# A change to a kernel

A Trainium2 kernel in raw Bass. Each change is traced through the code before it is run; then its result is given, and at the end why.

## The inputs

From the reference program:

~~~python
kernel_name = 'mk_gnn_resnorm_d2_gnn_r32_95b544'
~~~

The reference program's inputs, by name, type and shape:

~~~text
x: float32 [50000, 64]
src: int32 [100000]
dst: int32 [100000]
L0_gnn_gamma: float32 [64]
L0_gnn_beta: float32 [64]
L0_gnn_W1: float32 [128, 128]
L0_gnn_b1: float32 [128]
L0_gnn_W2: float32 [128, 64]
L0_gnn_b2: float32 [64]
L1_gnn_U: float32 [64, 64]
L1_gnn_V: float32 [64, 64]
~~~

## The kernel

This version passes the check below. Parts that the changes do not touch are left out, as marked.

~~~python
import concourse.bass as bass
from concourse import mybir
from contextlib import ExitStack
F32 = mybir.dt.float32
BF16 = mybir.dt.bfloat16
I32 = mybir.dt.int32
ALU = mybir.AluOpType
ACT = mybir.ActivationFunctionType
AX = mybir.AxisListType
N = 50000
E = 100000
C = 64
HID = 128
P = 128
EPS = 1e-5
S = 4
GE = S * P
U = 4
G = U * -(-E // (U * GE))
T = G * S
EP = G * GE
IDX_COLS = T + U * S
MW = P // 2 + 1
D = 4
DM = D * P
K = -(-(N // 2) // DM)
MP = K * DM
NP = 2 * MP
NEED = -(-(E - N + N - (K - 1) * 2 * DM + 2 * MW) // P)
NEED_STEP = 2 * DM // P
BODY_NODES = U * GE // (2 * DM)
NODES_FROM = -(-(NEED + S) // (U * S))
BODIES = G // U
NODES_HEAD = 3
Q_IN = BODY_NODES * (BODIES - NODES_FROM)
# ... lines 36 to 47 stand in the diff
    return not isinstance(g, int) or g >= 2
def gnn_kernel(nc, x, src_cols, dst_cols, dst_prev_cols, dst_next_cols, dst_rows, dst_prev_rows, dst_low,
               gamma, beta, W1, b1, W2, b2, U_t, V_t, out):
    y_dram = nc.dram_tensor("y_dram", [MP, 2 * C], F32, kind="Internal").ap()
    mask_dram = nc.dram_tensor("mask_dram", [2, EP], BF16, kind="Internal").ap()
    ctx = ExitStack()
    with ctx:
        def sb(name, shape, dt=F32):
            return ctx.enter_context(nc.sbuf_tensor(name, shape, dt))
        def sem(name):
            return ctx.enter_context(nc.semaphore(name))
        agg = sb("agg", [P, MP])
        ident = sb("ident", [P, P])
        ones = sb("ones", [P, P])
# ... lines 62 to 74 left out
        wh = sb("wh", [P, HID])
        w2 = sb("w2", [HID, C])
        b1c = sb("b1c", [P, 1])
        b1f = sb("b1f", [P, 1])
        b2c = sb("b2c", [P, 1])
        gam = sb("gam", [P, 1])
# ... lines 81 to 86 stand in the diff
        zero = sb("zero", [P, 1])
        idx = [sb(f"idx{h}", [P, 2 * S], I32) for h in range(2)]
        xx = [sb(f"xx{u}", [P, S, 2 * C]) for u in range(U)]
        xsxd = [sb(f"xsxd{u}", [P, GE]) for u in range(U)]
        masks = [sb(f"masks{u}", [P, GE], BF16) for u in range(U)]
        hid = [sb(f"hid{i}", [P, GE]) for i in range(2)]
        runmax = [sb(f"runmax{i}", [P, GE]) for i in range(2)]
        mrow = sb("mrow", [P, S, C])
        onehot = [sb(f"onehot{i}", [P, S, 2 * MW]) for i in range(2)]
# ... lines 96 to 102 stand in the diff
        std = sb("std", [P, 2, 2 * D])
        rstd = sb("rstd", [P, 2 * D])
        bank = [ctx.enter_context(nc.psum_tensor(f"bank{i}", [P, 512], F32)) for i in range(8)]
        ps_xt, ps_h, ps_m = bank[0], bank[1], bank[2]
        ps_bt = bank[3][:, :].rearrange("p (s c) -> p s c", s=S)
        ps_sel = bank[4][:, 0:S * MW].rearrange("p (s m) -> p s m", s=S)
# ... lines 109 to 115 stand in the diff
        s_edges = sem("edge_tables_loaded")
        s_weights = sem("weights_loaded")
        s_pool = sem("pool_constants")
        s_const = sem("dve_constants")
# ... lines 120 to 129 stand in the diff
        s_std = sem("std_ready")
        s_bias = sem("bias_product")
        s_wready = sem("layer0_weights_ready")
# ... lines 133 to 139 stand in the diff
        s_xs = sem("xs_copied")
        s_xd = sem("xd_scanned")
        s_h = sem("hidden_product")
        s_relu = sem("hidden_ready")
        s_m = sem("message_product")
        s_ms = sem("max_scanned")
        s_bt = sem("max_transposed")
        s_btc = sem("max_rows_copied")
        s_hot = sem("onehot_ready")
        s_sel = sem("windows_ready")
        s_add = sem("windows_added")
# ... lines 151 to 155 left out
        class NodeSems:
            def __init__(self, tag):
                self.loaded = [sem(f"{tag}_rows_loaded{i}") for i in range(2)]
                self.t = sem(f"{tag}_rows_transposed")
# ... lines 160 to 165 stand in the diff
                self.std = sem(f"{tag}_std")
                self.rstd = sem(f"{tag}_rstd")
                self.res = sem(f"{tag}_normed")
                self.clear = sem(f"{tag}_agg_cleared")
                self.stored = [sem(f"{tag}_stored{i}") for i in range(2)]
        class Step:
            def __init__(self, h, j):
                self.h, self.j = h, j
            def group(self, back):
                return self.h * 2 + (self.j - back)
            def slot(self, back):
                return (self.j - back) % 2
            def turns(self, back):
                return self.h + (self.j - back) // 2
        def node_steps_after(lag):
            return [Step(q // 2, q % 2) for q in range(Q_IN, K + 3 + lag)]
        n0, n1 = NodeSems("n0"), NodeSems("n1")
        x_flat = x.rearrange("(m r) c -> m (r c)", r=2)
        x_nodes = x_flat.rearrange("(k p j) c -> k p (j c)", p=P, j=D)
        y_nodes = y_dram.rearrange("(k p j) c -> k p (j c)", p=P, j=D)
        out_nodes = out.rearrange("(m r) c -> m (r c)", r=2).rearrange("(k p j) c -> k p (j c)", p=P, j=D)
# ... lines 187 to 194 stand in the diff
            for h in range(2):
                sp.dma_start(idx[h][:, :], src_cols[:, 2 * S * h:2 * S * (h + 1)]).then_inc(s_idx[h], 16)
# ... lines 197 to 211 stand in the diff
                sp.dma_start(idx[h][:, :],
                             src_cols[:, bass.ds(it * (U * S) + (U * S + 2 * S * h), 2 * S)]).then_inc(loaded[h], 16)
            def body0(it, reuse):
                for h in range(2):
                    for u in (2 * h, 2 * h + 1):
                        load_masks(it * U + u, u, reuse)
                    load_idx(it, h, s_gather, s_idx)
            def node_step(q, ns, src, dst, lag):
                if live(q.group(-1)):
                    if reused(q.group(-1)):
                        sp.wait_ge(ns.t, q.group(0))
                    node_load(q.group(-1), q.slot(-1), ns, src)
                if live(q.group(lag + 3)):
                    sp.wait_ge(ns.res, q.group(lag + 2))
                    sp.dma_start(dst[bass.ds(q.group(lag + 3) * -1 + (K - 1), 1), :, :].rearrange("k p c -> (k p) c"),
                                 res[q.slot(lag + 3)][:, :]).then_inc(ns.stored[q.slot(lag + 3)], 16)
            def node_load(g, i, ns, src):
                sp.dma_start(xt[i][:, :], src[bass.ds(g * -1 + (K - 1), 1), :, :].rearrange("k p c -> (k p) c")
                             ).then_inc(ns.loaded[i], 16)
            def all_stored(ns):
                for i in range(2):
                    sp.wait_ge(ns.stored[i], 16 * ((K + 1 - i) // 2))
            def nodes0(h, j):
                node_step(Step(h, j), n0, x_nodes, y_nodes, 0)
# ... lines 236 to 256 left out
            for h in range(2):
                sp.dma_start(idx[h][:, :], src_cols[:, 2 * S * h:2 * S * (h + 1)]).then_inc(s_idx1[h], 16)
# ... lines 259 to 270 left out
            for q in node_steps_after(1):
                node_step(q, n1, y_nodes, out_nodes, 1)
            all_stored(n1)
            for h in range(2):
                sp.wait_ge(s_idx[h], 16 * (BODIES + 1))
                sp.wait_ge(s_idx1[h], 16 * (BODIES + 1))
        @block.gpsimd
        def _(pool):
            pool.memset(ident[:, :], 0.0).then_inc(s_pool, 1)
            pool.memset(ones[:, :], 1.0).then_inc(s_pool, 1)
            pool.memset(zero[:, :], 0.0).then_inc(s_pool, 1)
# ... lines 282 to 285 left out
            pool.affine_select(out=ident[:, :], in_=ident[:, :], compare_op=ALU.not_equal, fill=1.0,
                               base=0, pattern=[[-1, P]], channel_multiplier=1).then_inc(s_pool, 1)
            def gather_group(it, u, table, loaded, gathered):
                h = u // 2
                if u % 2 == 0:
                    pool.wait_ge(loaded[h], it * 16 + 16)
                pool.sem_inc(s_clear, 1)
                for s in range(S):
                    col = (u % 2) * S + s
                    pool.indirect_dma_start(out=xx[u][:, s, 0:C], out_offset=None, in_=table,
                                            in_offset=bass.IndirectOffsetOnAxis(ap=idx[h][:, col:col + 1], axis=0),
# ... lines 297 to 302 stand in the diff
                    gather_group(it, u, x, s_idx, s_gather)
            for i in range(2):
                pool.wait_ge(n0.stored[i], 16 * ((K + 1 - i) // 2))
            for u in range(U):
                gather_group(0, u, y_rows, s_idx1, s_gather1)
            with pool.Fori(1, G // U) as it:
# ... lines 309 to 312 left out
        def _(act):
            for dst, s_ in ((dcol, dst_cols), (dprev, dst_prev_cols), (dnext, dst_next_cols)):
                act.dma_start(dst[:, :], s_).then_inc(s_edges, 16)
            act.dma_start(mb[:, :], dst_low.to_broadcast([P, T])).then_inc(s_edges, 16)
# ... lines 317 to 321 left out
            act.dma_start(w2[:, :], W2).then_inc(s_weights, 16)
            act.dma_start(b1c[:, :], b1).then_inc(s_weights, 16)
            for lo in (0, C):
                act.dma_start(b2c[lo:lo + C, :], b2).then_inc(s_weights, 16)
                act.dma_start(gam[lo:lo + C, :], gamma).then_inc(s_weights, 16)
                act.dma_start(bet[lo:lo + C, :], beta).then_inc(s_weights, 16)
            act.wait_ge(s_pool, 7)
            for lo in (0, C):
                act.dma_start(bdu[lo:lo + C, lo:lo + C], U_t).then_inc(s_wu, 16)
                act.dma_start(bdv[lo:lo + C, lo:lo + C], V_t).then_inc(s_wu, 16)
            act.wait_ge(s_tab, 3)
            act.dma_start(mask_dram[0:1, :].rearrange("a (p n) -> (a p) n", p=P), carry_row[:, :]
# ... lines 334 to 428 stand in the diff
                for j in range(2):
                    nodes1(it - NODES_FROM, j)
            with act.Fori(NODES_FROM + NODES_HEAD, BODIES) as it:
                for j in range(2):
                    nodes1(it - NODES_FROM, j)
            for q in node_steps_after(1):
                node_step(q, n1, 1)
        @block.vector
        def _(dve):
            dve.memset(epsc[:, :], EPS).then_inc(s_const, 1)
            for t in runmax:
                dve.memset(t[C:P, :], 0.0).then_inc(s_const, 1)
            dve.wait_ge(s_pool, 7)
            dve.tensor_copy(iota_p, iota_i[:, :]).then_inc(s_const, 1)
            dve.memset(cmat[:, :], 0.0).then_inc(s_const, 1)
            dve.wait_ge(s_const, 5)
            for lo in (0, C):
                dve.memset(cmat[lo:lo + C, lo:lo + C], -1.0 / C).then_inc(s_const, 1)
            dve.wait_ge(s_const, 7)
            dve.tensor_tensor(cmat[:, :], cmat[:, :], ident[:, :], ALU.add).then_inc(s_const, 1)
# ... lines 449 to 452 left out
            dve.tensor_scalar(reset_row[:, :], carry_row[:, :], 1.0, BIG, ALU.subtract, ALU.mult
# ... lines 454 to 460 left out
            dve.wait_ge(s_tab, 5)
            dve.tensor_tensor(rel[:, :], dcol[:, :], mb2[:, :], ALU.subtract).then_inc(s_tab, 1)
            dve.tensor_tensor(rel_end[:, :], dcol[:, :], dnext[:, :], ALU.is_equal).then_inc(s_tab, 1)
            dve.wait_ge(s_tab, 8)
# ... lines 465 to 511 stand in the diff
                    skip_runtime_bounds_check_because="half of a node's number, from a table clamped at zero")
                return starts
            def add_windows(g, ps, ready, added):
                starts = window_starts(g)
                dve.wait_ge(ready, g + 1)
                for s in range(S):
                    w = agg[:, bass.ds(starts[s], MW)]
                    if s:
                        dve.wait_ge(added, g * S + s)
                    dve.tensor_tensor(w, w, ps[:, s, :], ALU.add).then_inc(added, 1)
            def build_onehot(g, i, table, ready):
                dve.tensor_tensor(onehot[i][:, :, :],
# ... lines 524 to 573 stand in the diff
                                      rstd[:, :].unsqueeze(2).to_broadcast([P, 2 * D, C]), ALU.mult
                                      ).then_inc(ns.res, 1)
# ... lines 576 to 610 stand in the diff
                    if reuse:
                        dve.wait_ge(s_sel1, g - 1)
                    build_onehot(g, u % 2, rel, s_hot1)
                if add:
                    if not first_add:
                        dve.wait_ge(s_add1, (g - 1) * S)
                    add_windows(g - 1, ps_win[(u - 1) % 2], s_sel1, s_add1)
            def body1(it, nodes):
                for u in range(U):
                    step1(it * U + u, u, True, True, True)
                    if u % 2:
                        nodes(it - NODES_FROM, u // 2)
            for g in range(U):
                step1(g, g, True, g >= 1, g >= 2, g == 1)
            with dve.Fori(1, NODES_FROM) as it:
                body1(it, no_nodes)
            for it in range(NODES_FROM, NODES_FROM + NODES_HEAD):
                body1(it, nodes1)
            with dve.Fori(NODES_FROM + NODES_HEAD, BODIES) as it:
# ... lines 630 to 697 stand in the diff
                    for r in range(2):
                        last = pe.matmul(ps[r * C:(r + 1) * C, s, :], rows(s), hot[:, s, r * MW:(r + 1) * MW],
                                         start=True, stop=True)
# ... lines 701 to 724 stand in the diff
                              start=False, stop=True).then_inc(ns.uv, 1)
# ... lines 726 to 733 stand in the diff
            def nodes0(h, j):
                node_step(Step(h, j), n0, 0)
            def nodes1(h, j):
                node_step(Step(h, j), n1, 1)
            def no_nodes(h, j):
# ... lines 739 to 757 stand in the diff
                pe.wait_ge(s_gather1[u], it * (S * 16) + S * 16)
                pe.wait_ge(s_hot1, g + 1)
                if reuse:
                    pe.wait_ge(s_add1, (g - 1) * S)
                windows(lambda s: xx[u][:, s, 0:C], onehot[u % 2], ps_win[u % 2], s_sel1)
            def body1(it, nodes):
                for u in range(U):
                    step1(it * U + u, u, it, True)
                    if u % 2 == 0:
                        nodes(it - NODES_FROM, u // 2)
            for g in range(U):
                step1(g, g, 0, g >= 2)
            with pe.Fori(1, NODES_FROM) as it:
                body1(it, no_nodes)
            pe.wait_ge(s_wu, 64)
            for it in range(NODES_FROM, NODES_FROM + NODES_HEAD):
                body1(it, nodes1)
            with pe.Fori(NODES_FROM + NODES_HEAD, BODIES) as it:
                body1(it, nodes1)
            for q in node_steps_after(1):
                node_step(q, n1, 1)
def kernel(x, src, dst, L0_gnn_gamma, L0_gnn_beta, L0_gnn_W1, L0_gnn_b1, L0_gnn_W2, L0_gnn_b2, L1_gnn_U, L1_gnn_V):
# ... lines 780 to 818 left out
~~~

## The check

Each version is built for the chip and then run in the instruction-level simulator with its race detector on. The run must end, and the outputs must be finite and agree with the reference within bounds. A version can fail by a data race, a semaphore race, a deadlock, NaN or inf, wrong values, a read of memory that it has not written, or a refusal by the build. The simulator fills memory that was never written with NaN and refuses most reads of bytes that still belong to an earlier tile. The race detector takes semaphore waits and drains, with what follows from them, as order. Queue order serves between TensorE's matmuls and transposes, except in the row-tile case below; on another engine it does not order a compute instruction's write after an earlier compute instruction's read, whatever the distance. It also counts as data races, when nothing orders them, two engines on one PSUM bank and 32-partition quadrant, reads included; two matmuls from different row tiles of one tiling mode into one bank and quadrant; and two Pool instructions in which different Q7 cores both read or both write the same 16 partitions, the cores being counted from each operand's start partition. A wait on an engine's compute instruction covers its earlier compute instructions. Most reads of SBUF or PSUM bytes last written under another tensor's name are refused, padding included.

## Change 1, to the kernel above

~~~diff
--- before.py
+++ after.py
@@ -36,12 +36,14 @@
 assert BODY_NODES == 2 and NEED + NEED_STEP * (K - 1) <= T
 XR = N // P
 XT = N - XR * P
-XC = 5
+XC = 3
 XRC = XR // XC
-XB = 6
-XN = XRC // XB
-assert XC * XRC == XR and XB * XN == XRC
+XH = XRC // 2
+SG = 2 * XC
+assert XC * XRC == XR and 2 * XH == XRC and XRC <= 512
 BIG = 3.0e38
+def past(n):
+    return not isinstance(n, int) or n > 0
 def live(g):
     return not isinstance(g, int) or 0 <= g < K
 def reused(g):
@@ -81,6 +83,9 @@
         bet = sb("bet", [P, 1])
         bdu = sb("bdu", [P, P])
         bdv = sb("bdv", [P, P])
+        x_tail = sb("x_tail", [XT, C])
+        bn = sb("bn", [P, C, XC, 6])
+        dev = sb("dev", [P, C * SG])
         statrow = sb("statrow", [P, 2, 2, C])
         cols = sb("cols", [P, 8])
         epsc = sb("epsc", [P, 1])
@@ -96,7 +101,8 @@
         cmat = sb("cmat", [P, P])
         xt = [sb(f"xt{i}", [P, DM]) for i in range(2)]
         in_t = [sb(f"in_t{i}", [P, DM]) for i in range(2)]
-        act_t = [sb(f"act_t{i}", [P, DM]) for i in range(2)]
+        act_t = sb("act_t", [P, DM])
+        res_t = sb("res_t", [P, DM])
         sq = sb("sq", [P, DM])
         res = [sb(f"res{i}", [P, DM]) for i in range(2)]
         ssq = sb("ssq", [P, 2, 2 * D])
@@ -109,7 +115,7 @@
         iota_p = bank[4][:, 320:320 + 2 * MW]
         ps_in = bank[5]
         ps_cen = bank[6:8]
-        ps_sum, ps_ssq, ps_mean, ps_cols = bank[0], bank[1], bank[2][:, 0:C], bank[3]
+        ps_sum, ps_ssq, ps_cols = bank[0], bank[1], bank[3]
         ps_win = [b[:, 0:S * MW].rearrange("p (s m) -> p s m", s=S) for b in bank[0:2]]
         ps_uv = bank[2]
         s_xl = [sem(f"x_loaded{c}") for c in range(XC + 1)]
@@ -120,10 +126,9 @@
         s_wu = sem("weights_uv_loaded")
         s_tab = sem("tables_step")
         s_maskrows = sem("mask_rows_stored")
-        s_sum = sem("x_summed")
-        s_mean = sem("mean_ready")
-        s_cen = sem("x_centred")
-        s_sq = sem("x_squared")
+        s_bn = sem("load_statistics")
+        s_sum = sem("means_summed")
+        s_dev = sem("deviations")
         s_ssq = sem("squares_summed")
         s_st = sem("statistics_step")
         s_colp = sem("statistics_columns")
@@ -133,7 +138,8 @@
         s_aggz = sem("agg_zeroed")
         s_idx = [sem(f"idx_loaded{h}") for h in range(2)]
         s_gather = [sem(f"gathered{u}") for u in range(U)]
-        s_mask = [sem(f"masks_loaded{u}") for u in range(U)]
+        s_carry = [sem(f"carry_masks_loaded{u}") for u in range(U)]
+        s_reset = [sem(f"reset_masks_loaded{u}") for u in range(U)]
         s_clear = sem("gather_slots_clear")
         s_pre = sem("loop_rows_marked")
         s_t = sem("x_transposed")
@@ -160,6 +166,7 @@
                 self.copy = sem(f"{tag}_rows_copied")
                 self.uv = sem(f"{tag}_uv_product")
                 self.act = sem(f"{tag}_relu")
+                self.sum = sem(f"{tag}_residual")
                 self.cen = sem(f"{tag}_centred")
                 self.sq = sem(f"{tag}_squared")
                 self.ssq = sem(f"{tag}_squares_summed")
@@ -187,8 +194,12 @@
         y_rows = y_dram.rearrange("m (r c) -> (m r) c", r=2)
         x_stat = x[0:XR * P, :].rearrange("(p n) c -> p (n c)", p=P)
         xs_view = agg[:, 0:XR * C]
-        x_tail = agg[0:XT, XR * C:XR * C + C]
-        last0, last1 = G + 3, G + 1
+        def bn_field(n):
+            return bn[:, :, :, :].rearrange("p c l (e q) -> p (c l e) q", e=2)[:, :, n]
+        DEPTH = 5
+        HEAD = 2
+        def stages(g):
+            return [q for q in range(DEPTH + 1) if 0 <= g - q < G]
         block = ctx.enter_context(nc.Block())
         @block.sync
         def _(sp):
@@ -197,15 +208,15 @@
             for c in range(XC):
                 sp.dma_start(xs_view[:, c * XRC * C:(c + 1) * XRC * C],
                              x_stat[:, c * XRC * C:(c + 1) * XRC * C]).then_inc(s_xl[c], 16)
-            sp.dma_start(x_tail, x[XR * P:N, :]).then_inc(s_xl[XC], 16)
+            sp.dma_start(x_tail[:, :], x[XR * P:N, :]).then_inc(s_xl[XC], 16)
             sp.wait_ge(s_maskrows, 32)
             def load_masks(g, u, reuse):
-                if reuse:
-                    sp.wait_ge(s_ms, g - U + 1)
-                for row, lo in ((1, 0), (0, C)):
+                for row, lo, loaded, scanned in ((0, C, s_carry, s_xd), (1, 0, s_reset, s_ms)):
+                    if reuse:
+                        sp.wait_ge(scanned, g - U + 1)
                     sp.dma_start(masks[u][lo:lo + C, :],
                                  mask_dram[row:row + 1, bass.ds(g * GE, GE)].to_broadcast([C, GE])
-                                 ).then_inc(s_mask[u], 16)
+                                 ).then_inc(loaded[u], 16)
             def load_idx(it, h, gathered, loaded):
                 for u in (2 * h, 2 * h + 1):
                     sp.wait_ge(gathered[u], it * S * 16 + S * 16)
@@ -297,6 +308,10 @@
                                             ).then_inc(gathered[u], 16)
             for u in range(U):
                 gather_group(0, u, x, s_idx, s_gather)
+            pool.memset(agg[:, XR * C:MP], 0.0).then_inc(s_aggz, 1)
+            for c in range(XC):
+                pool.wait_ge(s_bn, (c + 1) * C)
+                pool.memset(agg[:, c * XRC * C:(c + 1) * XRC * C], 0.0).then_inc(s_aggz, 1)
             with pool.Fori(1, G // U) as it:
                 for u in range(U):
                     pool.wait_ge(s_t, it * U + (u - U + 1))
@@ -334,95 +349,90 @@
                           ).then_inc(s_maskrows, 16)
             act.dma_start(mask_dram[1:2, :].rearrange("a (p n) -> (a p) n", p=P), reset_row[:, :]
                           ).then_inc(s_maskrows, 16)
-            for c in range(XC):
-                act.wait_ge(s_cen, c + 1)
-                v = xs_view[:, c * XRC * C:(c + 1) * XRC * C]
-                act.activation(v, v, ACT.Square).then_inc(s_sq, 1)
-            act.wait_ge(s_cen, XC + 1)
-            act.activation(x_tail, x_tail, ACT.Square).then_inc(s_sq, 1)
-            act.wait_ge(s_st, 6)
+            act.wait_ge(s_st, 7)
             act.activation(cols[:, 2:3], cols[:, 1:2], ACT.Sqrt, bias=epsc[:, :]).then_inc(s_std, 1)
-            def mark(g, it, u, reuse):
+            def mark(g, it, u):
                 act.wait_ge(s_gather[u], it * (S * 16) + S * 16)
-                if reuse:
+                if past(g - U + 1):
                     act.wait_ge(s_t, g - U + 1)
                 for s in range(S):
                     last = act.activation(xx[u][:, s, C:2 * C], xx[u][:, s, 0:C], ACT.Copy,
                                           scale=first[:, bass.ds(g * S + s, 1)])
                 last.then_inc(s_pre, 1)
-            def step(g, it, u, stages, reuse):
-                if 1 in stages:
+            def step(g, it, u, has):
+                if 1 in has:
                     a, ua = g - 1, (u - 1) % U
                     act.wait_ge(s_t, a + 1)
-                    if reuse:
+                    if past(a - U + 2):
                         act.wait_ge(s_h, a - U + 2)
                     act.copy(xsxd[ua][0:C, :], ps_xt[0:C, :]).then_inc(s_xs, 1)
-                if 2 in stages:
+                if 2 in has:
                     b, i = g - 2, u % 2
                     act.wait_ge(s_h, b + 1)
-                    if reuse:
+                    if past(b - 1):
                         act.wait_ge(s_m, b - 1)
                     act.activation(hid[i][:, :], ps_h[:, :], ACT.Relu, bias=b1f[:, :]).then_inc(s_relu, 1)
-                if 3 in stages:
-                    d = g - 3
+                if 4 in has:
+                    d = g - 4
                     act.wait_ge(s_bt, d + 1)
-                    if reuse:
+                    if past(d):
                         act.wait_ge(s_sel, d)
                     act.copy(mrow[:, :, :], ps_bt[:, :, 0:C]).then_inc(s_btc, 1)
-                if 0 in stages:
-                    mark(g, it, u, reuse)
+                if 0 in has:
+                    mark(g, it, u)
             act.wait_ge(s_tab, 6)
-            mark(0, 0, 0, False)
+            mark(0, 0, 0)
             act.wait_ge(s_wready, 1)
-            for g in range(1, U):
-                step(g, 0, g, [q for q in range(4) if g >= q], False)
+            for g in range(1, HEAD * U):
+                step(g, g // U, g % U, stages(g))
             def node_step(q, ns, lag):
                 back = lag + 1
+                if not lag and live(q.group(1)):
+                    act.wait_ge(ns.act, q.group(0))
                 if live(q.group(back + 1)):
                     act.wait_ge(ns.ssq, q.group(back))
                     i = q.slot(back + 1)
-                    if reused(q.group(back + 1)):
+                    if past(q.group(back + 2)):
                         act.wait_ge(ns.rstd, q.group(back + 2))
                     act.activation(std[:, i, :], ssq[:, i, :], ACT.Sqrt, bias=epsc[:, :], scale=1.0 / C
                                    ).then_inc(ns.std, 1)
-                if live(q.group(lag)):
-                    r, i = q.group(lag), q.slot(lag)
-                    if reused(r):
-                        act.wait_ge(ns.cen, q.group(lag + 1))
-                    if lag:
-                        act.wait_ge(ns.uv, q.group(lag - 1))
-                        act.activation(act_t[i][:, :], ps_uv[:, :], ACT.Relu).then_inc(ns.act, 1)
-                    else:
-                        act.wait_ge(s_add, r * NEED_STEP + NEED)
-                        act.activation(act_t[i][:, :], agg[:, bass.ds(r * -DM + (K - 1) * DM, DM)], ACT.Relu,
-                                       bias=b2c[:, :]).then_inc(ns.act, 1)
-                if live(q.group(0)):
+                if not lag and live(q.group(1)):
+                    act.copy(agg[:, bass.ds(q.group(1) * -DM + (K - 1) * DM, DM)],
+                             zero[:, :].to_broadcast([P, DM])).then_inc(ns.clear, 1)
+                if not lag and live(q.group(0)):
+                    r = q.group(0)
+                    if past(r):
+                        act.wait_ge(ns.sum, r)
+                    act.wait_ge(s_add, r * NEED_STEP + NEED)
+                    act.activation(act_t[:, :], agg[:, bass.ds(r * -DM + (K - 1) * DM, DM)], ACT.Relu,
+                                   bias=b2c[:, :]).then_inc(ns.act, 1)
+                if lag and live(q.group(0)):
                     act.wait_ge(ns.t, q.group(-1))
-                    if reused(q.group(0)):
-                        act.wait_ge(ns.cen, q.group(1))
+                    if past(q.group(1)):
+                        act.wait_ge(ns.sum, q.group(1))
                     act.copy(in_t[q.slot(0)][:, :], ps_in[:, :]).then_inc(ns.copy, 1)
                 if live(q.group(back)):
                     act.wait_ge(ns.cen, q.group(back - 1))
-                    if not isinstance(q.h, int) or q.group(back) >= 1:
+                    if past(q.group(back)):
                         act.wait_ge(ns.ssq, q.group(back))
                     act.activation(sq[:, :], ps_cen[q.slot(back)][:, :], ACT.Square).then_inc(ns.sq, 1)
             def body0(it, nodes):
                 for u in range(U):
-                    step(it * U + u, it, u, range(4), True)
+                    step(it * U + u, it, u, range(DEPTH + 1))
                     if u % 2:
                         nodes(it - NODES_FROM, u // 2)
             def nodes0(h, j):
                 node_step(Step(h, j), n0, 0)
             def nodes1(h, j):
                 node_step(Step(h, j), n1, 1)
-            with act.Fori(1, NODES_FROM) as it:
+            with act.Fori(HEAD, NODES_FROM) as it:
                 body0(it, lambda h, j: None)
             for it in range(NODES_FROM, NODES_FROM + NODES_HEAD):
                 body0(it, nodes0)
             with act.Fori(NODES_FROM + NODES_HEAD, BODIES) as it:
                 body0(it, nodes0)
-            for g in range(G, last0):
-                step(g, None, g % U, [q for q in range(1, 4) if g - q < G], True)
+            for g in range(G, G + DEPTH):
+                step(g, g // U, g % U, stages(g))
             for q in node_steps_after(0):
                 node_step(q, n0, 0)
             for it in range(NODES_FROM, NODES_FROM + NODES_HEAD):
@@ -465,47 +475,62 @@
             dve.scalar_tensor_tensor(out=rel_end[:, :], in0=rel_end[:, :], scalar=-1000.0, in1=rel[:, :],
                                      op0=ALU.mult, op1=ALU.add).then_inc(s_tab, 1)
             dve.wait_ge(s_tab, 9)
-            def slots(b):
-                return b[:, 0:XB * C].rearrange("p (r c) -> p c r", c=C)
+            for c in range(XC):
+                dve.wait_ge(s_xl[c], 16)
+                v = xs_view[:, c * XRC * C:(c + 1) * XRC * C].rearrange("p (n c) -> p c n", c=C)
+                with dve.Fori(0, C // 8) as f:
+                    for k in range(8):
+                        dve.bn_stats(bn[:, bass.ds(f * 8 + k, 1), c, :].rearrange("p o q -> p (o q)"),
+                                     v[:, bass.ds(f * 8 + k, 1), :].rearrange("p o n -> p (o n)")).then_inc(s_bn, 1)
             dve.wait_ge(s_sum, 1)
-            dve.tensor_reduce(statrow[:, 0, 0, :], slots(ps_sum), AX.X, ALU.add).then_inc(s_st, 1)
+            dve.tensor_reduce(statrow[:, 0, 1, :], ps_sum[:, 0:C * SG].rearrange("p (c g) -> p c g", g=SG), AX.X,
+                              ALU.add).then_inc(s_st, 1)
             dve.wait_ge(s_st, 1)
-            for h in range(2):
-                dve.tensor_scalar(statrow[:, 0, 1 - h, :], statrow[:, 0, 0, :], 1.0 / N, None, ALU.mult
-                                  ).then_inc(s_st, 1)
-                dve.wait_ge(s_st, 2 + h)
-            dve.tensor_copy(ps_mean, statrow[:, 0, 0, :]).then_inc(s_mean, 1)
-            dve.wait_ge(s_mean, 1)
-            for c in range(XC):
-                v = xs_view[:, c * XRC * C:(c + 1) * XRC * C].rearrange("p (n c) -> p n c", c=C)
-                dve.tensor_tensor(v, v, ps_mean.unsqueeze(1).to_broadcast([P, XRC, C]), ALU.subtract
-                                  ).then_inc(s_cen, 1)
-            dve.tensor_tensor(x_tail, x_tail, ps_mean[0:XT, :], ALU.subtract).then_inc(s_cen, 1)
+            dve.scalar_tensor_tensor(out=statrow[:, 0, 0, :], in0=statrow[:, 0, 1, :], scalar=float(XH),
+                                     in1=ps_sum[:, C * SG:C * SG + C], op0=ALU.mult, op1=ALU.add).then_inc(s_st, 1)
+            dve.wait_ge(s_st, 2)
+            dve.tensor_scalar(statrow[:, 0, 1, :], statrow[:, 0, 0, :], 1.0 / N, None, ALU.mult).then_inc(s_st, 1)
+            dve.wait_ge(s_st, 3)
+            dve.tensor_copy(statrow[:, 0, 0, :], statrow[:, 0, 1, :])
+            mean = statrow[:, 0, 1, :]
+            dve.tensor_tensor(dev[:, :].rearrange("p (c g) -> p c g", g=SG),
+                              bn_field(1).rearrange("p (c g) -> p c g", g=SG),
+                              mean.unsqueeze(2).to_broadcast([P, C, SG]), ALU.subtract).then_inc(s_dev, 1)
+            dve.tensor_tensor(x_tail[:, :], x_tail[:, :], mean[0:XT, :], ALU.subtract).then_inc(s_dev, 1)
+            dve.wait_ge(s_dev, 2)
+            dve.tensor_tensor(dev[:, :], dev[:, :], dev[:, :], ALU.mult).then_inc(s_dev, 1)
+            dve.tensor_tensor(x_tail[:, :], x_tail[:, :], x_tail[:, :], ALU.mult).then_inc(s_dev, 1)
+            dve.wait_ge(s_dev, 4)
+            dve.scalar_tensor_tensor(out=dev[:, :], in0=dev[:, :], scalar=float(XH), in1=bn_field(2), op0=ALU.mult,
+                                     op1=ALU.add).then_inc(s_dev, 1)
             dve.wait_ge(s_ssq, 1)
-            dve.tensor_reduce(statrow[:, 1, 0, :], slots(ps_ssq), AX.X, ALU.add).then_inc(s_st, 1)
+            dve.tensor_reduce(statrow[:, 1, 1, :], ps_ssq[:, 0:C * SG].rearrange("p (c g) -> p c g", g=SG), AX.X,
+                              ALU.add).then_inc(s_st, 1)
             dve.wait_ge(s_st, 4)
-            dve.tensor_scalar(statrow[:, 1, 1, :], statrow[:, 1, 0, :], 1.0, None, ALU.mult).then_inc(s_st, 1)
-            dve.memset(agg[:, :], 0.0).then_inc(s_aggz, 1)
+            dve.tensor_tensor(statrow[:, 1, 0, :], statrow[:, 1, 1, :], ps_ssq[:, C * SG:C * SG + C], ALU.add
+                              ).then_inc(s_st, 1)
+            dve.wait_ge(s_st, 5)
+            dve.tensor_copy(statrow[:, 1, 1, :], statrow[:, 1, 0, :]).then_inc(s_st, 1)
             dve.wait_ge(s_colp, 1)
             dve.tensor_scalar(cols[:, 0:1], ps_cols[:, 0:1], 1.0, None, ALU.mult)
             dve.tensor_scalar(cols[:, 1:2], ps_cols[:, 1:2], 1.0 / N, None, ALU.mult).then_inc(s_st, 1)
             dve.wait_ge(s_std, 1)
             dve.reciprocal(cols[:, 3:4], cols[:, 2:3]).then_inc(s_st, 1)
-            dve.wait_ge(s_st, 7)
+            dve.wait_ge(s_st, 8)
             dve.wait_ge(s_weights, 16 * 11)
             dve.tensor_tensor(cols[:, 4:5], cols[:, 3:4], gam[:, :], ALU.mult).then_inc(s_st, 1)
             dve.tensor_tensor(wh[C:P, :], wa[C:P, :], wb[C:P, :], ALU.subtract).then_inc(s_st, 1)
-            dve.wait_ge(s_st, 9)
+            dve.wait_ge(s_st, 10)
             dve.tensor_tensor(cols[:, 5:6], cols[:, 0:1], cols[:, 4:5], ALU.mult).then_inc(s_st, 1)
-            dve.wait_ge(s_st, 10)
+            dve.wait_ge(s_st, 11)
             dve.tensor_tensor(cols[:, 6:7], bet[:, :], cols[:, 5:6], ALU.subtract).then_inc(s_st, 1)
             dve.tensor_scalar(wh[0:C, :], wb[0:C, :], cols[0:C, 4:5], None, ALU.mult)
             dve.tensor_scalar(wh[C:P, :], wh[C:P, :], cols[C:P, 4:5], None, ALU.mult).then_inc(s_st, 1)
             dve.wait_ge(s_bias, 1)
             dve.tensor_tensor(b1f[:, :], ps_cols[:, 2:3], b1c[:, :], ALU.add).then_inc(s_st, 1)
-            dve.wait_ge(s_st, 13)
-            dve.wait_ge(s_aggz, 1)
+            dve.wait_ge(s_st, 14)
             dve.memset(cols[:, 7:8], 0.0).then_inc(s_wready, 1)
+            dve.wait_ge(s_aggz, XC + 1)
             def window_starts(g):
                 _, starts = nc.values_load_multi_w_load_instructions(
                     mb[0:1, bass.ds(g * S, S)], engines=[mybir.EngineType.DVE], min_val=0, max_val=N // 2 - 1,
@@ -524,50 +549,68 @@
                                   iota_p.unsqueeze(1).to_broadcast([P, S, 2 * MW]),
                                   table[:, bass.ds(g * S, S)].unsqueeze(2).to_broadcast([P, S, 2 * MW]),
                                   ALU.is_equal).then_inc(ready, 1)
-            def step(g, it, u, stages, reuse, first_a=False, first_b=False, first_d=False):
-                if 1 in stages:
+            def step(g, it, u, has):
+                if 1 in has:
                     a, ua = g - 1, (u - 1) % U
-                    ita = it if u else it - 1
                     dve.wait_ge(s_t, a + 1)
-                    dve.wait_ge(s_mask[ua], ita * 32 + 32)
-                    if reuse:
+                    dve.wait_ge(s_carry[ua], (it if u >= 1 else it - 1) * 16 + 16)
+                    if past(a - U + 2):
                         dve.wait_ge(s_h, a - U + 2)
-                    if not first_a:
+                    start = 0.0
+                    if past(a):
                         dve.wait_ge(s_xd, a)
-                    dve.tensor_tensor_scan(
-                        xsxd[ua][C:P, :], masks[ua][C:P, :], ps_xt[C:P, :],
-                        0.0 if first_a else xsxd[(ua - 1) % U][C:P, GE - 1:GE], ALU.mult, ALU.add).then_inc(s_xd, 1)
-                if 3 in stages:
-                    d = g - 3
-                    if reuse:
+                        start = xsxd[(ua - 1) % U][C:P, GE - 1:GE]
+                    dve.tensor_tensor_scan(xsxd[ua][C:P, :], masks[ua][C:P, :], ps_xt[C:P, :], start,
+                                           ALU.mult, ALU.add).then_inc(s_xd, 1)
+                if 5 in has:
+                    d = g - 5
+                    if past(d):
                         dve.wait_ge(s_sel, d)
                     build_onehot(d, 0, rel_end, s_hot)
-                if 2 in stages:
-                    b, i = g - 2, u % 2
-                    dve.wait_ge(s_m, b + 1)
-                    if reuse:
-                        dve.wait_ge(s_bt, b - 1)
-                    if not first_b:
-                        dve.wait_ge(s_ms, b)
-                    dve.tensor_tensor_scan(
-                        runmax[i][0:C, :], masks[(u - 2) % U][0:C, :], ps_m[0:C, :],
-                        0.0 if first_b else runmax[1 - i][0:C, GE - 1:GE], ALU.add, ALU.max).then_inc(s_ms, 1)
-                if 3 in stages:
-                    if not first_d:
+                if 3 in has:
+                    c, i, uc = g - 3, (u - 3) % 2, (u - 3) % U
+                    dve.wait_ge(s_m, c + 1)
+                    dve.wait_ge(s_reset[uc], (it if u >= 3 else it - 1) * 16 + 16)
+                    if past(c - 1):
+                        dve.wait_ge(s_bt, c - 1)
+                    start = 0.0
+                    if past(c):
+                        dve.wait_ge(s_ms, c)
+                        start = runmax[1 - i][0:C, GE - 1:GE]
+                    dve.tensor_tensor_scan(runmax[i][0:C, :], masks[uc][0:C, :], ps_m[0:C, :], start,
+                                           ALU.add, ALU.max).then_inc(s_ms, 1)
+                if 5 in has:
+                    if past(d):
                         dve.wait_ge(s_add, d * S)
                     add_windows(d, ps_sel, s_sel, s_add)
-            for g in range(1, U):
-                step(g, 0, g, [q for q in range(1, 4) if g >= q], False, g == 1, g == 2, g == 3)
-            def node_step(q, ns, lag, clear):
+            for g in range(1, HEAD * U):
+                step(g, g // U, g % U, stages(g))
+            def node_step(q, ns, lag):
                 back = lag + 1
+                if live(q.group(lag)):
+                    r = q.group(lag)
+                    if past(r):
+                        dve.wait_ge(ns.cen, r)
+                    if lag:
+                        dve.wait_ge(ns.uv, q.group(lag - 1))
+                        dve.scalar_tensor_tensor(out=res_t[:, :], in0=ps_uv[:, :], scalar=0.0,
+                                                 in1=in_t[q.slot(lag)][:, :], op0=ALU.max, op1=ALU.add
+                                                 ).then_inc(ns.sum, 1)
+                    else:
+                        dve.wait_ge(ns.t, q.group(-1))
+                        dve.wait_ge(ns.act, q.group(-1))
+                        dve.tensor_tensor(res_t[:, :].rearrange("q (j p) -> q j p", j=D),
+                                          ps_in[:, :].rearrange("q (j p) -> q j p", j=D),
+                                          act_t[:, :].rearrange("q (p j) -> q j p", j=D), ALU.add
+                                          ).then_inc(ns.sum, 1)
                 if live(q.group(back + 1)):
                     i = q.slot(back + 1)
                     dve.wait_ge(ns.std, q.group(back))
-                    if not isinstance(q.h, int) or q.group(back + 1) >= 1:
+                    if past(q.group(back + 1)):
                         dve.wait_ge(ns.res, q.group(back + 1))
                     dve.reciprocal(rstd[:, :], std[:, i, :]).then_inc(ns.rstd, 1)
                     dve.wait_ge(ns.rstd, q.group(back))
-                    if reused(q.group(back + 1)):
+                    if past(q.turns(back + 1)):
                         dve.wait_ge(ns.stored[i], q.turns(back + 1) * 16)
                     dve.tensor_tensor(res[i][:, :].rearrange("p (r c) -> p r c", c=C),
                                       ps_cen[i][:, :].rearrange("p (r c) -> p r c", c=C),
@@ -576,35 +619,31 @@
                 if live(q.group(back)):
                     i = q.slot(back)
                     dve.wait_ge(ns.sq, q.group(back - 1))
-                    if reused(q.group(back)):
+                    if past(q.group(back + 1)):
                         dve.wait_ge(ns.std, q.group(back + 1))
                     dve.tensor_reduce(ssq[:, i, :], sq[:, :].rearrange("p (r c) -> p r c", c=C), AX.X, ALU.add
                                       ).then_inc(ns.ssq, 1)
-                if clear and live(q.group(1)):
-                    dve.wait_ge(ns.act, q.group(0))
-                    dve.tensor_copy(agg[:, bass.ds(q.group(1) * -DM + (K - 1) * DM, DM)],
-                                    zero[:, :].to_broadcast([P, DM])).then_inc(ns.clear, 1)
             def nodes0(h, j):
-                node_step(Step(h, j), n0, 0, True)
+                node_step(Step(h, j), n0, 0)
             def nodes1(h, j):
-                node_step(Step(h, j), n1, 1, False)
+                node_step(Step(h, j), n1, 1)
             def no_nodes(h, j):
                 pass
             def body0(it, nodes):
                 for u in range(U):
-                    step(it * U + u, it, u, range(1, 4), True)
+                    step(it * U + u, it, u, range(DEPTH + 1))
                     if u % 2:
                         nodes(it - NODES_FROM, u // 2)
-            with dve.Fori(1, NODES_FROM) as it:
+            with dve.Fori(HEAD, NODES_FROM) as it:
                 body0(it, no_nodes)
             for it in range(NODES_FROM, NODES_FROM + NODES_HEAD):
                 body0(it, nodes0)
             with dve.Fori(NODES_FROM + NODES_HEAD, BODIES) as it:
                 body0(it, nodes0)
-            for g in range(G, last0):
-                step(g, g // U, g % U, [q for q in range(1, 4) if g - q < G], True)
+            for g in range(G, G + DEPTH):
+                step(g, g // U, g % U, stages(g))
             for q in node_steps_after(0):
-                node_step(q, n0, 0, True)
+                node_step(q, n0, 0)
             dve.wait_ge(n0.clear, K)
             def step1(g, u, build, add, reuse, first_add=False):
                 if build:
@@ -630,68 +669,65 @@
                 body1(it, nodes1)
             step1(G, 0, False, True, True)
             for q in node_steps_after(1):
-                node_step(q, n1, 1, False)
+                node_step(q, n1, 1)
         @block.tensor
         def _(pe):
             pe.wait_ge(s_pool, 7)
-            def sum_rows(ps, ready, done):
-                w = XB * C
-                for c in range(XC):
-                    ready(c)
-                    v = xs_view[:, c * XRC * C:(c + 1) * XRC * C]
-                    pe.matmul(ps[:, 0:w], ones[:, :], v[:, 0:w], start=(c == 0), stop=False)
-                    with pe.Fori(1, XN) as n:
-                        pe.matmul(ps[:, 0:w], ones[:, :], xs_view[:, bass.ds(n * w + c * XRC * C, w)],
-                                  start=False, stop=False)
-                ready(XC)
-                pe.matmul(ps[:, 0:C], ones[0:XT, :], x_tail, start=False, stop=True).then_inc(done, 1)
-            sum_rows(ps_sum, lambda c: pe.wait_ge(s_xl[c], 16), s_sum)
-            sum_rows(ps_ssq, lambda c: pe.wait_ge(s_sq, c + 1), s_ssq)
-            pe.wait_ge(s_st, 5)
+            pe.wait_ge(s_bn, XC * C)
+            pe.matmul(ps_sum[:, 0:C * SG], ones[:, :], bn_field(1), start=True, stop=True)
+            pe.wait_ge(s_xl[XC], 16)
+            pe.matmul(ps_sum[:, C * SG:C * SG + C], ones[0:XT, :], x_tail[:, :], start=True, stop=True
+                      ).then_inc(s_sum, 1)
+            pe.wait_ge(s_dev, 5)
+            pe.matmul(ps_ssq[:, 0:C * SG], ones[:, :], dev[:, :], start=True, stop=True)
+            pe.matmul(ps_ssq[:, C * SG:C * SG + C], ones[0:XT, :], x_tail[:, :], start=True, stop=True
+                      ).then_inc(s_ssq, 1)
+            pe.wait_ge(s_st, 6)
             for q in range(2):
                 last = pe.matmul(ps_cols[:, q:q + 1], statrow[0:1, q, :, :].rearrange("p a c -> p (a c)"),
                                  ones[0:1, 0:1], start=True, stop=True)
             last.then_inc(s_colp, 1)
-            pe.wait_ge(s_st, 12)
+            pe.wait_ge(s_st, 13)
             pe.matmul(ps_cols[:, 2:3], wa[C:P, :], cols[C:P, 6:7], start=True, stop=True).then_inc(s_bias, 1)
             pe.wait_ge(s_wready, 1)
             pe.wait_ge(s_const, 8)
-            def step(g, u, stages, reuse, it=None):
-                if 1 in stages:
+            def step(g, u, has):
+                if 1 in has:
                     a, ua = g - 1, (u - 1) % U
                     pe.wait_ge(s_pre, a + 1)
-                    if reuse:
+                    if past(a):
                         pe.wait_ge(s_xs, a)
                         pe.wait_ge(s_xd, a)
                     for s in range(S):
                         last = pe.transpose(ps_xt[:, s * P:(s + 1) * P], xx[ua][:, s, :], ident[:, :])
                     last.then_inc(s_t, 1)
-                if 2 in stages:
+                if 2 in has:
                     b, i = g - 2, u % 2
                     pe.wait_ge(s_xs, b + 1)
                     pe.wait_ge(s_xd, b + 1)
-                    if reuse:
+                    if past(b):
                         pe.wait_ge(s_relu, b)
-                    pe.matmul(ps_h[:, :], wh[:, :], xsxd[(u - 2) % U][:, :], start=True, stop=True
-                              ).then_inc(s_h, 1)
-                if 3 in stages:
-                    d, j = g - 3, (u - 3) % 2
+                    pe.matmul(ps_h[:, :], wh[:, :], xsxd[(u - 2) % U][:, :], start=True, stop=True).then_inc(s_h, 1)
+                if 3 in has:
+                    c, i = g - 3, (u - 3) % 2
+                    pe.wait_ge(s_relu, c + 1)
+                    if past(c):
+                        pe.wait_ge(s_ms, c)
+                    pe.matmul(ps_m[0:C, :], w2[:, :], hid[i][:, :], start=True, stop=True).then_inc(s_m, 1)
+                if 4 in has:
+                    d, i = g - 4, u % 2
                     pe.wait_ge(s_ms, d + 1)
-                    if reuse:
+                    if past(d):
                         pe.wait_ge(s_btc, d)
                     for s in range(S):
-                        last = pe.transpose(ps_bt[:, s, :], runmax[j][:, s * P:(s + 1) * P], ident[:, :])
+                        last = pe.transpose(ps_bt[:, s, :], runmax[i][:, s * P:(s + 1) * P], ident[:, :])
                     last.then_inc(s_bt, 1)
-                if 2 in stages:
-                    pe.wait_ge(s_relu, b + 1)
-                    if reuse:
-                        pe.wait_ge(s_ms, b)
-                    pe.matmul(ps_m[0:C, :], w2[:, :], hid[i][:, :], start=True, stop=True).then_inc(s_m, 1)
-                if 3 in stages:
-                    pe.wait_ge(s_btc, d + 1)
-                    pe.wait_ge(s_hot, d + 1)
-                    if reuse:
-                        pe.wait_ge(s_add, d * S)
+                if 5 in has:
+                    e = g - 5
+                    pe.wait_ge(s_btc, e + 1)
+                    pe.wait_ge(s_hot, e + 1)
+                    if past(e * S):
+                        pe.wait_ge(s_add, e * S)
                     windows(lambda s: mrow[:, s, :], onehot[0], ps_sel, s_sel)
             def windows(rows, hot, ps, done):
                 for s in range(S):
@@ -701,24 +737,20 @@
                 last.then_inc(done, 1)
             def node_step(q, ns, lag):
                 if live(q.group(lag + 1)):
-                    e, i = q.group(lag + 1), q.slot(lag + 1)
-                    pe.wait_ge(ns.copy, q.group(lag))
-                    pe.wait_ge(ns.act, q.group(lag))
-                    if reused(e):
+                    i = q.slot(lag + 1)
+                    pe.wait_ge(ns.sum, q.group(lag))
+                    if past(q.group(lag + 2)):
                         pe.wait_ge(ns.res, q.group(lag + 2))
                     for j in range(D):
-                        a = (act_t[i][:, :].rearrange("q (j p) -> q j p", j=D) if lag else
-                             act_t[i][:, :].rearrange("q (p j) -> q j p", j=D))[:, j, :]
-                        dst = ps_cen[i][:, j * P:(j + 1) * P]
-                        pe.matmul(dst, a, cmat[:, :], start=True, stop=False)
-                        last = pe.matmul(dst, in_t[i][:, j * P:(j + 1) * P], cmat[:, :], start=False, stop=True)
+                        last = pe.matmul(ps_cen[i][:, j * P:(j + 1) * P], res_t[:, j * P:(j + 1) * P], cmat[:, :],
+                                         start=True, stop=True)
                     last.then_inc(ns.cen, 1)
                 if lag and live(q.group(1)):
                     r, i = q.group(1), q.slot(1)
                     pe.wait_ge(ns.copy, q.group(0))
                     pe.wait_ge(s_add1, r * NEED_STEP + NEED)
-                    if not isinstance(r, int) or r >= 1:
-                        pe.wait_ge(ns.act, r)
+                    if past(r):
+                        pe.wait_ge(ns.sum, r)
                     pe.matmul(ps_uv[:, :], bdu[:, :], in_t[i][:, :], start=True, stop=False)
                     pe.matmul(ps_uv[:, :].rearrange("q (j p) -> q j p", j=D), bdv[:, :],
                               agg[:, bass.ds(r * -DM + (K - 1) * DM, DM)].rearrange("q (p j) -> q j p", j=D),
@@ -726,8 +758,8 @@
                 if live(q.group(0)):
                     i = q.slot(0)
                     pe.wait_ge(ns.loaded[i], q.turns(0) * 16 + 16)
-                    if not isinstance(q.h, int) or q.group(0) >= 1:
-                        pe.wait_ge(ns.copy, q.group(0))
+                    if past(q.group(0)):
+                        pe.wait_ge(ns.copy if lag else ns.sum, q.group(0))
                     for j in range(D):
                         last = pe.transpose(ps_in[:, j * P:(j + 1) * P], xt[i][:, j * P:(j + 1) * P], ident[:, :])
                     last.then_inc(ns.t, 1)
@@ -739,19 +771,19 @@
                 pass
             def body0(it, nodes):
                 for u in range(U):
-                    step(it * U + u, u, range(1, 4), True)
+                    step(it * U + u, u, range(DEPTH + 1))
                     if u % 2 == 0:
                         nodes(it - NODES_FROM, u // 2)
-            for g in range(1, U):
-                step(g, g, [q for q in range(1, 4) if g >= q], g >= 2)
-            with pe.Fori(1, NODES_FROM) as it:
+            for g in range(1, HEAD * U):
+                step(g, g % U, stages(g))
+            with pe.Fori(HEAD, NODES_FROM) as it:
                 body0(it, no_nodes)
             for it in range(NODES_FROM, NODES_FROM + NODES_HEAD):
                 body0(it, nodes0)
             with pe.Fori(NODES_FROM + NODES_HEAD, BODIES) as it:
                 body0(it, nodes0)
-            for g in range(G, last0):
-                step(g, g % U, [q for q in range(1, 4) if g - q < G], True)
+            for g in range(G, G + DEPTH):
+                step(g, g % U, stages(g))
             for q in node_steps_after(0):
                 node_step(q, n0, 0)
             def step1(g, u, it, reuse):
~~~

### Trace

1. Hunks in order.
- Constants: XC=3, XRC=130, XH=65, SG=6; `past`.
- SBUF: new `x_tail`, `bn` [P,64,3,6], `dev` [P,384], single `act_t`, `res_t`.
- `ps_mean` (bank 2) removed.
- Semaphores: `s_bn`, `s_dev`, `s_carry`, `s_reset`, `ns.sum`.
- `bn_field`, DEPTH=5, HEAD=2, `stages`.
- SP: mask halves wait separately on `s_xd` and `s_ms`.
- Pool: zeroes `agg` after the first gathers.
- ACT: squares removed; `mrow` copy at stage 4; clears `agg`; layer-0 `in_t` copy and layer-1 relu removed.
- DVE: `bn_stats` statistics; scan at stage 3, one-hot and windows at stage 5; residual into `res_t`.
- PE: new statistic matmuls; stages 1 to 5; one centring matmul per block.

2. Constants. G=4·49=196, BODIES=49, K=49, MP=25088, NEED=ceil((100000−49152+130)/128)=399, NODES_FROM=ceil(403/16)=26, Q_IN=46. The `bn` view: `q` splits into e=2 triples, so a field has 64·3·2=384 columns, one per half of 65 rows, which matches XH. The tail goes to columns 384:448 of the same bank. Its `start=True` clears bits, not data, as the Trainium skill page "PSUM — Partial Sum Buffer" states, and nothing accumulates afterwards. The variance is 65·(mean−μ)² plus field 2, plus the squared tail. The printed lines do not define the field layout of `bn_stats`; the arithmetic is consistent if field 2 is the sum of squared deviations.

3. `s_st` counts: reduce 1, combine 2, scale 3, reduce 4, add 5, copy 6 (PE waits 6), cols 7 (ACT waits 7), reciprocal 8, then 9, 10, 11, 12, 13 (PE waits 13), `b1f` 14. All match. The copy into `statrow[:,0,0,:]` follows `wait_ge(s_st, 3)`, which covers the earlier read, and PE's wait on 6 covers the copy. `x_tail` is rewritten after `s_sum` 1; `s_dev` 2, 4, 5 order the chain. `agg` chunks are zeroed after `s_bn` (c+1)·64, and DVE waits `s_aggz` 4. The four memsets write disjoint columns with the same core owning the same partitions.

4. Does `mrow` survive the move to stage 4? ACT step g copies group d=g−4 after `s_bt` d+1 and `s_sel` d, the windows of group d−1, issued by PE at step g as stage 5. PE there needs `s_btc` e+1=d, from ACT step g−1, and `s_hot` d, from DVE step g. DVE step g first needs `s_t` g (PE stage 1, step g) and `s_sel` g−5 (PE step g−1). PE stage 1 of step g+1 waits `s_pre` g+1, issued last in ACT step g. No cycle. PE stage 4 waits `s_ms` g−3 from DVE step g−1; `runmax` parity agrees, since (u−3)%2 for group c and u%2 for group d both equal the group's parity.

5. Bank 4 holds `iota_p` (DVE reads) and `ps_sel` (PE writes). `build_onehot(d)` follows `s_sel` d; windows d follow `s_hot` d+1; `add_windows(d)` waits `s_sel` d+1; windows d+1 wait `s_add` (d+1)·4. The two engines alternate. Bank 0: ACT reads partitions 0:64 and DVE 64:128, different quadrants.

6. Masks. Group a uses `s_carry[ua]` at 16·(a//4)+16: a=0 gives 16, a=3 (g=4, u=0, it−1=0) gives 16. `s_reset` for c=195 at g=198, u=2: it−1=48, 784, the last load. SP reloads slot u after `s_xd` and `s_ms` g−3, so after the readers of group g−4. SP loading group g waits for scan g−4 at DVE step g−1, while DVE needs carry g at step g+1. `load_idx` comes after masks 2h+1 and feeds gathers four groups ahead; masks g+1 need DVE step g, which needs gathers only up to g−1. This closes without deadlock.

7. Does the deeper pipeline starve `act.wait_ge(s_add, r*8+399)`? At r=0: body 26, u=1, ACT has finished step 105. 399 adds require group 99 (`s_add` 400), done in DVE step 104, which needs PE step 104. Those depend on ACT steps up to 104 only. At r=1: need 407, group 101, DVE step 106, ACT after step 107. PE reaches step 106 through node_step q=0 after step 104 (a transpose only), and DVE passes node_step q=0 after step 105, waiting `ns.act` 1, given by ACT at q=0. PE node_step q comes one step before DVE's; at q=1 (after step 106) it waits `ns.sum` 1, done after DVE step 105. The margin holds, and the pattern repeats every two steps.

8. The clear of `agg` on ACT. At step q it waits `ns.act` q, so the relu of group q−1 is complete, then overwrites that region. Adds into it finished earlier: the relu waited `s_add`. Do later windows touch it? The NEED bound is unchanged, and regions descend as before. DVE waits `n0.clear` K before layer 1. A broadcast input from `zero` to fp32 SBUF is legal; `zero` is covered by `s_pool` 7.

9. Layer-0 node buffers. `act_t`: relu r waits `ns.sum` r. `res_t`: DVE waits `ns.cen` r. `ps_in` (bank 5): PE transpose q waits `ns.sum` q; DVE waits `ns.t` q+1. One PSUM input only. `ps_cen[i]` of group e: ACT's Square and DVE's normalise read the same bank; normalise e follows `ns.std` e+1, after `ssq` e, after Square e. PE overwrites after `ns.res` e−1, group e−2. In ACT step q, sqrt of group q−2 waits `ssq` q−1 (DVE q−1); DVE q waits `ns.act` q+1, issued after it; Square q−1 waits `cen` q, which needs `res` q−2 from DVE q−1. No cycle.

10. Layer 0 to layer 1. First `res_t` write in layer 1 (r=0, no `cen` wait): PE's last n0 centring precedes `n0.res` K through DVE's own waits. `in_t` is now first written in layer 1, by ACT, before PE's `ns.copy` wait. `ps_in` first n1 transpose: PE has waited `n0.sum` 49. `ps_uv` (bank 2): last layer-0 reader is the scan 195, covered by PE's `s_ms` 196. `ps_cen` first n1 writes at e=0,1 have no `res` wait but follow `n1.sum`, after DVE's n0 normalises; `n1.sum` covers earlier DVE instructions.

11. Layer-1 loop. ACT copy q waits `ns.sum` q−1, so group q−2's residual, which followed its `uv`; `in_t` slot is free. `uv` r waits `sum` r. DVE at q handles r=q−1, waiting `uv` q; `in_t` is ordered through `uv` after `copy`. PE `uv` r=q−1 needs `s_add1` 8r+399, unchanged. Register expressions such as `it − 1` and `e*S` follow existing forms.

12. Statistic banks into the loop. Banks 0, 1, 3 are read by DVE before `s_wready`, which PE waits on. The memset that raises it covers all earlier DVE reads. A strided moving operand `bn_field(1)` of 384 fp32 columns is within limits.

13. No fault follows from the printed lines. The riskiest new accesses are the ACT clear of `agg`, closed by `act.wait_ge(ns.act, q.group(0))`, and the Pool zeroing, closed by `pool.wait_ge(s_bn, (c + 1) * C)`; the `bn_stats` field layout remains the open risk. The forecast is a pass.

Verdict before the run: it passes the check (chance of passing: 66 in 100).

### Result

The version passed the check.

## Why change 1 passed

A near version failed with a data race:

~~~text
RaceCondition: Single-core race (core 0)
WRITE(cols) without proper synchronization with prior op WRITE(cols) which is DVE instruction #82, but this WRITE is only synchronized with DVE instructions through #17.
Prior Instruction I-1975 : DVE TensorCopy wait:S[dve_constants]>=8 out=[dt.float32@cols_set+7:[[8, 128], [1, 1]]] in=[dt.float32@zero_set:[[1, 128], [1, 1]]]  update:S[load_statistics]++1
Current Instruction I-2121 : DVE TensorCopy wait:S[dve_constants]>=8 out=[dt.float32@cols_set+7:[[8, 128], [1, 1]]] in=[dt.float32@zero_set:[[1, 128], [1, 1]]]  update:S[load_statistics]++1
~~~

From that version to this one:

~~~diff
--- before.py
+++ after.py
@@ -311,5 +311,5 @@
             pool.memset(agg[:, XR * C:MP], 0.0).then_inc(s_aggz, 1)
             for c in range(XC):
-                pool.wait_ge(s_bn, c + 1)
+                pool.wait_ge(s_bn, (c + 1) * C)
                 pool.memset(agg[:, c * XRC * C:(c + 1) * XRC * C], 0.0).then_inc(s_aggz, 1)
             with pool.Fori(1, G // U) as it:
@@ -481,8 +481,6 @@
                 with dve.Fori(0, C // 8) as f:
                     for k in range(8):
-                        last = dve.bn_stats(bn[:, bass.ds(f * 8 + k, 1), c, :].rearrange("p o q -> p (o q)"),
-                                            v[:, bass.ds(f * 8 + k, 1), :].rearrange("p o n -> p (o n)"))
-                dve.wait_ge(s_const, 8)
-                dve.tensor_copy(cols[:, 7:8], zero[:, :]).then_inc(s_bn, 1)
+                        dve.bn_stats(bn[:, bass.ds(f * 8 + k, 1), c, :].rearrange("p o q -> p (o q)"),
+                                     v[:, bass.ds(f * 8 + k, 1), :].rearrange("p o n -> p (o n)")).then_inc(s_bn, 1)
             dve.wait_ge(s_sum, 1)
             dve.tensor_reduce(statrow[:, 0, 1, :], ps_sum[:, 0:C * SG].rearrange("p (c g) -> p c g", g=SG), AX.X,
@@ -676,5 +674,5 @@
         def _(pe):
             pe.wait_ge(s_pool, 7)
-            pe.wait_ge(s_bn, XC)
+            pe.wait_ge(s_bn, XC * C)
             pe.matmul(ps_sum[:, 0:C * SG], ones[:, :], bn_field(1), start=True, stop=True)
             pe.wait_ge(s_xl[XC], 16)
~~~

The tightest place is the completion signal of the `bn_stats` loops. Pool overwrites the `agg` chunk that they read, and PE reads the `bn` that they write.

Here each `bn_stats` carries `.then_inc(s_bn, 1)`, which gives 8·8=64 increments per chunk. `pool.wait_ge(s_bn, (c + 1) * C)` waits for 64, 128 and 192, and `pe.wait_ge(s_bn, XC * C)` waits for 192. Each instruction writes its own slice of `bn`, so no byte is written twice.

The near version signalled through a marker, `dve.tensor_copy(cols[:, 7:8], zero[:, :]).then_inc(s_bn, 1)`, issued once per chunk. The message names two such copies, I-1975 and I-2121, both writing `cols_set+7` and waiting only on `dve_constants>=8`. The later copy is ordered behind DVE only through #17, while the earlier copy is #82; `s_const` reaches 8 at the `cmat` add, before the table instructions, so #17 is likely the last of those, covered by `dve.wait_ge(s_tab, 9)`. The gap of 65 fits 64 `bn_stats` plus the copy, so these are likely chunks 0 and 1.

The rule comes from the message and the check: two DVE writes to the same bytes need a semaphore wait or a drain between them. The Trainium skill page "PSUM — Partial Sum Buffer" calls the VectorE queue strict FIFO, and both copies write zero, so harm on a chip is unlikely (not run).

The passing version writes `cols[:, 7:8]` once, in the memset that raises `s_wready`, so no earlier write pairs with it.

The trace in hindsight. Step 3 decided the place at issue, with the Pool wait on `s_bn` at (c+1)·64; step 13 named that line again. PE's wait for 192, which orders the read of `bn_field(1)`, was never checked.

Step 2 rested on a guessed `bn_stats` field layout; the run settles it for the simulator. Step 6 relied on SP loop lines that are left out. Step 8's "regions descend as before" relied on the left-out host tables. The legality of the broadcast copy (step 8), the register expressions (step 11) and the strided operand (step 12) was assumed; the build and simulator accepted them, and the chip is not run.

To carry over. When a loop of DVE instructions must signal completion in raw Bass, check whether the increment sits on the working instructions, with the waits scaled to their count, or on a marker write. A marker repeated into the same bytes needs a wait that covers its previous write, or an explicit drain, before it is written again.
